# A change to a kernel

A Trainium2 kernel in Tile for eight cores. Each change is traced through the code before it is run; then its result is given, and at the end why.

## The inputs

From the reference program:

~~~python
kernel_name = 'mk_flamingo_gated_d1_seqx_r4_d6f9ee'
~~~

The reference program's inputs, by name, type and shape, before any split over the cores:

~~~text
x: bfloat16 [16, 100, 512]
ctx_512: bfloat16 [16, 361, 128]
g_xattn: bfloat16 [1]
g_ffn: bfloat16 [1]
L0_xattn_Wq: bfloat16 [512, 512]
L0_xattn_Wkv_expand: bfloat16 [1024, 128]
L0_xattn_Wout: bfloat16 [512, 512]
L0_ffn_router_w: bfloat16 [512, 8]
L0_ffn_gate_w: bfloat16 [8, 512, 1024]
L0_ffn_up_w: bfloat16 [8, 512, 1024]
L0_ffn_down_w: bfloat16 [8, 1024, 512]
~~~

## The kernel

This version passes the check below.

~~~python
from contextlib import ExitStack
from concourse import bass, libnrt, mybir
from concourse.kernels.custom_comms.operand import get_peer_info
BF = mybir.dt.bfloat16
F32 = mybir.dt.float32
AF = mybir.ActivationFunctionType
ALU = mybir.AluOpType
AX = mybir.AxisListType
T = 100
H = 512
NH = 16
HD = 32
NE = 8
NI = 1024
C = 128
GROUPS = [list(range(8))]
NEG = -1.0e30
OFF = 200
FW = 520
def input_shard_spec():
    all8 = ("core_a", "core_b", "hbm")
    return {
        "x": (all8, None, None),
        "ctx_512": (all8, None, None),
        "L0_ffn_gate_w": (all8, None, None),
        "L0_ffn_up_w": (all8, None, None),
        "L0_ffn_down_w": (all8, None, None),
    }
def kernel(tc, ins, outs):
    with ExitStack() as st:
        emit(tc, st, ins, outs[0])
def emit(tc, st, ins, out):
    nc = tc.nc
    cst = st.enter_context(tc.sbuf_pool(name="cst", bufs=1))
    wk = st.enter_context(tc.sbuf_pool(name="wk", bufs=2))
    pp_ = st.enter_context(tc.psum_pool(name="ps", bufs=2))
    BUFS = {"tp": 2, "s": 2, "mm": 2, "pr": 2}
    def ps(shape, dt, tag):
        return pp_.tile(shape, dt, name=tag, tag=tag, bufs=BUFS[tag])
    def sb(shape, dt, name):
        return cst.tile(shape, dt, name=name)
    x, ctx = ins["x"], ins["ctx_512"]
    x_sb = sb([T, 2, H], BF, "x_sb")
    ctx_sb = sb([T, 2, 128], BF, "ctx_sb")
    wq_sb = [sb([128, 2, H], BF, f"wq_sb{i}") for i in range(2)]
    wkv_sb = sb([128, 8, 128], BF, "wkv_sb")
    wo_sb = sb([128, 4, H], BF, "wo_sb")
    rw_sb = sb([128, 4, NE], BF, "rw_sb")
    g_sb = sb([128, 2], BF, "g_sb")
    gw = sb([128, 4, NI], BF, "gw")
    uw = sb([128, 4, NI], BF, "uw")
    dw = sb([128, 8, H], BF, "dw")
    wq_v = ins["L0_xattn_Wq"][:, :].rearrange("(o p) f -> p o f", p=128)
    nc.sync.dma_start(out=x_sb[:, 0, :], in_=x[0])
    nc.sync.dma_start(out=wq_sb[0][:], in_=wq_v[:, 0:2])
    nc.sync.dma_start(out=x_sb[:, 1, :], in_=x[1])
    nc.sync.dma_start(out=wq_sb[1][:], in_=wq_v[:, 2:4])
    nc.sync.dma_start(out=wkv_sb[:], in_=ins["L0_xattn_Wkv_expand"][:, :].rearrange("(p o) f -> p o f", p=128))
    nc.sync.dma_start(out=ctx_sb[:], in_=ctx[:, 0:T, :].rearrange("b p f -> p b f"))
    nc.sync.dma_start(out=wo_sb[:], in_=ins["L0_xattn_Wout"][:, :].rearrange("(o p) f -> p o f", p=128))
    nc.sync.dma_start(out=g_sb[:, 0:1], in_=ins["g_xattn"][:].unsqueeze(0).broadcast_to([128, 1]))
    nc.sync.dma_start(out=g_sb[:, 1:2], in_=ins["g_ffn"][:].unsqueeze(0).broadcast_to([128, 1]))
    nc.sync.dma_start(out=rw_sb[:], in_=ins["L0_ffn_router_w"][:, :].rearrange("(o p) f -> p o f", p=128))
    nc.sync.dma_start(out=gw[:], in_=ins["L0_ffn_gate_w"][0].rearrange("(o p) f -> p o f", p=128))
    nc.sync.dma_start(out=uw[:], in_=ins["L0_ffn_up_w"][0].rearrange("(o p) f -> p o f", p=128))
    nc.sync.dma_start(out=dw[:], in_=ins["L0_ffn_down_w"][0].rearrange("(o p) f -> p o f", p=128))
    idn = sb([128, 128], BF, "idn")
    zw = sb([128, 256], BF, "zw")
    warm = sb([128, 1], F32, "warm")
    mask1 = sb([T, 4, T], BF, "mask1")
    q_bd = [sb([128, 4, 4, T], BF, f"q_bd{b}") for b in range(2)]
    selB = sb([116, NH, T], BF, "selB")
    ltri = sb([128, 128], BF, "ltri")
    ones = sb([128, 128], BF, "ones")
    v_aug = sb([T, 2, NH, HD + 1], BF, "v_aug")
    mhalf = sb([T, 2], F32, "mhalf")
    rhsB = [sb([116, T], BF, f"rhsB{b}") for b in range(2)]
    pT = [sb([T, NH, 128], BF, f"pT{b}") for b in range(2)]
    iotaL = sb([T, 2, 8, 16], BF, "iotaL")
    iotaC = sb([128, C], BF, "iotaC")
    rank8 = sb([T, NE], F32, "rank8")
    tg = sb([128, 2], F32, "tg")
    xn = sb([T, 2, H], BF, "xn")
    xnT = sb([128, 4, 2, T], BF, "xnT")
    wqT = sb([128, 4, H], BF, "wqT")
    woT = sb([128, 4, H], BF, "woT")
    wkvT = sb([128, 8, 128], BF, "wkvT")
    ctxT = sb([128, 2, T], BF, "ctxT")
    kT = sb([128, 4, 2, T], BF, "kT")
    cm = sb([128, NE], BF, "cm")
    x2 = sb([T, 2, H], F32, "x2")
    x2b = sb([T, 2, H], BF, "x2b")
    xn2 = sb([T, 2, H], BF, "xn2")
    oh = sb([T, 2, NE], BF, "oh")
    pg = sb([T, 2], F32, "pg")
    tx = [sb([128, 2, FW], BF, f"tx{b}") for b in range(2)]
    rx = [sb([128, 2, FW], BF, f"rx{b}") for b in range(2)]
    ty = [sb([128, 2, H], BF, f"ty{b}") for b in range(2)]
    ry = [sb([128, 2, H], BF, f"ry{b}") for b in range(2)]
    fin = [sb([T, 8, H], BF, f"fin{b}") for b in range(2)]
    selT = [sb([128, 2, T], BF, f"selT{b}") for b in range(2)]
    st.enter_context(tc.manual_schedule(engines={
        mybir.EngineType.PE, mybir.EngineType.Activation, mybir.EngineType.DVE, mybir.EngineType.Pool}))
    def copy(eng, out, in_):
        if eng == "a":
            nc.scalar.copy(out, in_)
        elif eng == "v":
            nc.vector.tensor_copy(out, in_)
        else:
            nc.gpsimd.tensor_copy(out, in_)
    def dummies(t, n, cols=128):
        for _ in range(n):
            nc.tensor.matmul(t, lhsT=zw[:, 0:t.shape[0]], rhs=zw[:, 0:cols], start=True, stop=True, skip_group_check=True)
    nc.vector.memset(zw[:], 0.0)
    nc.vector.memset(idn[:], 0.0)
    nc.vector.memset(selB[:], 0.0)
    nc.vector.memset(q_bd[0][:], 0.0)
    nc.vector.memset(mhalf[:], -0.5)
    nc.scalar.activation(warm[:], zw[:, 0:1], AF.Exp)
    nc.scalar.copy(q_bd[1][:].rearrange("p m j t -> p (m j t)"), zw[:, 0:1].broadcast_to([128, 16 * T]))
    nc.gpsimd.memset(mask1[:], 0.0)
    nc.gpsimd.affine_select(out=idn[:], in_=idn[:], pattern=[[-1, 128]], compare_op=ALU.not_equal, fill=1.0, base=0, channel_multiplier=1)
    nc.gpsimd.affine_select(out=selB[:], in_=selB[:], pattern=[[0, NH], [-1, T]], compare_op=ALU.not_equal, fill=1.0, base=-16, channel_multiplier=1)
    wp = ps([128, 256], F32, "pr")
    dummies(wp[:, 0:128], 30)
    rs = [sb([T, 1], F32, f"rs{b}") for b in range(2)]
    mv = [sb([T, 2], F32, f"mv{b}") for b in range(2)]
    def stats(b, src):
        s_ = wk.tile([T, 6], F32, name="stats")
        nc.vector.bn_stats(s_[:], src)
        nc.vector.bn_aggr(mv[b][:], s_[:])
        nc.vector.tensor_scalar(rs[b][:], mv[b][:, 1:2], 1e-5, None, ALU.add)
        nc.gpsimd.tensor_tensor(rs[b][:], rs[b][:], mhalf[:, 0:1], ALU.pow)
    def norm_in(b):
        nc.vector.tensor_scalar(xn[:, b, :], x_sb[:, b, :], mv[b][:, 0:1], rs[b][:], ALU.subtract, ALU.mult)
    def norm_in_T(b, eng):
        tp = ps([128, 4, T], BF, "tp")
        for k in range(4):
            nc.tensor.transpose(tp[:, k, :], xn[:, b, k * 128:(k + 1) * 128], idn[0:T, 0:T])
        copy(eng, xnT[:, :, b, :], tp[:])
    def wT_group(dst, src, o, eng, tag="tp"):
        tp = ps([128, 4, 128], BF, tag)
        for k in range(4):
            nc.tensor.transpose(tp[:, k, :], src[:, k * 128:(k + 1) * 128], idn[:])
        copy(eng, dst[:, :, o * 128:(o + 1) * 128], tp[:])
    def q_proj(b, engs):
        pq = ps([128, 4, T], F32, "mm")
        for m in range(4):
            for k in range(4):
                nc.tensor.matmul(pq[:, m, :], lhsT=wqT[:, k, m * 128:(m + 1) * 128], rhs=xnT[:, k, b, :], start=(k == 0), stop=(k == 3))
        for j in range(4):
            p0 = 32 * j
            if engs[j] == "a":
                nc.scalar.mul(q_bd[b][p0:p0 + 32, :, j], pq[p0:p0 + 32], HD ** -0.5)
            else:
                nc.vector.tensor_scalar(q_bd[b][p0:p0 + 32, :, j], pq[p0:p0 + 32], HD ** -0.5, None, ALU.mult)
    def wkv_T(hf, eng, tag="tp"):
        tp = ps([128, 4, 128], BF, tag)
        for k in range(4):
            nc.tensor.transpose(tp[:, k, :], wkv_sb[:, hf * 4 + k, :], idn[:])
        copy(eng, wkvT[:].rearrange("l m r -> l (m r)").rearrange("l (p o) -> l o p", o=8)[:, hf * 4:hf * 4 + 4, :], tp[:])
    def ctx_T(eng, tag="tp"):
        tp = ps([128, 2, T], BF, tag)
        for b in range(2):
            nc.tensor.transpose(tp[:, b, :], ctx_sb[:, b, :], idn[0:T, 0:T])
        copy(eng, ctxT[:], tp[:])
    def k_proj(m2, eng):
        pk = ps([128, 2, 2 * T], F32, "mm")
        for i in range(2):
            nc.tensor.matmul(pk[:, i, :], lhsT=wkvT[:, 2 * m2 + i, :], rhs=ctxT[:].rearrange("p b t -> p (b t)"), start=True, stop=True)
        copy(eng, kT[:, 2 * m2:2 * m2 + 2].rearrange("p m b t -> p m (b t)"), pk[:])
    def v_proj(b, eng):
        pv = ps([T, H], F32, "mm")
        nc.tensor.matmul(pv[:], lhsT=ctxT[:, b, :], rhs=wkvT[:, 4:8, :].rearrange("p a b -> p (a b)"), start=True, stop=True)
        copy(eng, v_aug[:, b, :, 0:HD], pv[:].rearrange("p (h d) -> p h d", d=HD))
    stats(0, x_sb[:, 0, :])
    wT_group(wqT, wq_sb[0][:, 0, :], 0, "a", "pr")
    stats(1, x_sb[:, 1, :])
    wT_group(wqT, wq_sb[0][:, 1, :], 1, "a", "pr")
    norm_in(0)
    wT_group(wqT, wq_sb[1][:, 0, :], 2, "a", "s")
    nc.gpsimd.affine_select(out=selB[0:16], in_=selB[0:16], pattern=[[-1, NH], [0, T]], compare_op=ALU.not_equal, fill=1.0, base=0, channel_multiplier=1)
    nc.gpsimd.affine_select(out=mask1[:], in_=mask1[:], pattern=[[0, 4], [-1, T]], compare_op=ALU.is_ge, fill=NEG, base=0, channel_multiplier=1)
    for b in range(2):
        nc.gpsimd.memset(rhsB[b][:], 0.0)
        nc.gpsimd.affine_select(out=rhsB[b][:], in_=rhsB[b][:], pattern=[[1, T]], compare_op=ALU.is_ge, fill=NEG, base=16, channel_multiplier=-1)
    wT_group(wqT, wq_sb[1][:, 1, :], 3, "v", "s")
    norm_in_T(0, "v")
    norm_in(1)
    wkv_T(0, "a", "tp")
    wkv_T(1, "a", "pr")
    ctx_T("v", "s")
    q_proj(0, "vava")
    norm_in_T(1, "v")
    k_proj(0, "v")
    k_proj(1, "a")
    nc.gpsimd.memset(v_aug[:, :, :, HD:HD + 1], 1.0)
    nc.gpsimd.memset(pT[0][:, :, T:128], 0.0)
    nc.gpsimd.memset(pT[1][:, :, T:128], 0.0)
    nc.gpsimd.memset(ones[:], 1.0)
    nc.gpsimd.memset(ltri[:], 1.0)
    nc.gpsimd.affine_select(out=ltri[:], in_=ltri[:], pattern=[[1, 128]], compare_op=ALU.is_gt, fill=0.0, base=0, channel_multiplier=-1)
    nc.gpsimd.iota(rank8[:], pattern=[[-1, NE]], base=8, channel_multiplier=0, allow_small_or_imprecise_dtypes=True)
    nc.gpsimd.iota(iotaL[:], pattern=[[16, 2], [0, 8], [1, 16]], base=-OFF, channel_multiplier=0, allow_small_or_imprecise_dtypes=True)
    nc.gpsimd.iota(iotaC[:], pattern=[[1, C]], base=-OFF, channel_multiplier=0, allow_small_or_imprecise_dtypes=True)
    for b in range(2):
        nc.gpsimd.memset(tx[b][:, :, H:FW], 0.0)
        nc.gpsimd.memset(fin[b][:], 0.0)
    def router_constants():
        pm = ps([128, NE], F32, "mm")
        for k in range(4):
            nc.tensor.matmul(pm[:], lhsT=ones[:], rhs=rw_sb[:, k, :], start=(k == 0), stop=(k == 3))
        nc.vector.tensor_scalar(cm[:], pm[:], -1.0 / H, None, ALU.mult)
    def exchange(dst, src, ns, stream, **kw):
        with tc.collective(replica_groups=GROUPS, shared_outs=[dst], sems=1, stream=stream) as cc:
            (recv,) = cc.sems
            inc = cc.remote_dma_broadcast_einops(dst, src, remote_sem=recv, **kw)
            cc.wait_inc(recv, inc, acquire=[dst], expected_ns=ns)
    def to_rank0(dst, src, stream):
        with tc.collective(replica_groups=GROUPS, shared_outs=[dst[:]], sems=1, stream=stream) as cc:
            (recv,) = cc.sems
            for arm in tc.SwitchCoreId([mybir.EngineType.Pool], n=256):
                me = arm.logical % 8
                first = arm.logical - me
                def physical(rank):
                    p = libnrt.logical_to_physical_core_id(first + rank, arm.node_id_4, trn_type="TRN2")
                    return type(arm.pa).from_phys(p, node_id=arm.node_id_4)
                peer = get_peer_info(arm.pa, physical(0))
                cc.remote_dma(dst[:, me, :], src[:], remote_sem=recv, pid=peer.peer_pid, routing_id=peer.peer_routing_id, dma_engine_mask=peer.peer_dma_mask)
                if me == 0:
                    n = sum(bin(get_peer_info(physical(r), physical(0)).peer_dma_mask).count("1") for r in range(8))
                    cc.wait_inc(recv, n, acquire=[dst[:]], expected_ns=2500)
    negm = [sb([T, NH], BF, f"negm{b}") for b in range(2)]
    o_sb = [sb([T, NH, HD], BF, f"o_sb{b}") for b in range(2)]
    oT = [sb([128, 4, T], BF, f"oT{b}") for b in range(2)]
    x2T = [sb([128, 4, T], BF, f"x2T{b}") for b in range(2)]
    pr = [None, None]
    mx = [sb([T, 8], F32, f"mx{b}") for b in range(2)]
    sel = [sb([T, 2, 8, 16], BF, f"sel{b}") for b in range(2)]
    def s1(b, m):
        p = ps([T, 4, T], F32, "s")
        for j in range(4):
            nc.tensor.matmul(p[:, j, :], lhsT=q_bd[b][:, m, j, :], rhs=kT[:, m, b, :], start=(j == 0), stop=False, skip_group_check=True)
        nc.tensor.matmul(p[:], lhsT=idn[0:T, 0:T], rhs=mask1[:], start=False, stop=True, skip_group_check=True)
        nc.vector.tensor_reduce(negm[b][:, 4 * m:4 * m + 4], p[:], axis=AX.X, op=ALU.max, negate=True)
    def negT(b):
        tp = ps([NH, T], BF, "tp")
        nc.tensor.transpose(tp[:], negm[b][:], idn[0:T, 0:T])
        nc.vector.tensor_copy(rhsB[b][0:NH, :], tp[:])
    def s2(b, m):
        p = ps([T, 4, T], F32, "pr")
        for j in range(4):
            nc.tensor.matmul(p[:, j, :], lhsT=selB[:, 4 * m + j, :], rhs=rhsB[b][:], start=(j == 0), stop=False, skip_group_check=True)
        nc.tensor.matmul(p[:], lhsT=kT[:, m, b, :], rhs=q_bd[b][:, m], start=False, stop=True, skip_group_check=True)
        nc.scalar.activation(pT[b][:, 4 * m:4 * m + 4, 0:T], p[:], AF.Exp)
    def pvn(b, hf):
        po = ps([128, 8, HD + 1], F32, "mm")
        for i in range(8):
            h = hf * 8 + i
            nc.tensor.matmul(po[:, i, :], lhsT=pT[b][:, h, :], rhs=v_aug[:, b, h, :], start=True, stop=True)
        rc = wk.tile([T, 8, 1], F32, name="rc")
        nc.vector.reciprocal(rc[:], po[0:T, :, HD:HD + 1])
        nc.vector.tensor_tensor(o_sb[b][:, hf * 8:hf * 8 + 8, :], po[0:T, :, 0:HD], rc[:].broadcast_to([T, 8, HD]), ALU.mult)
    def o_T(b):
        tp = ps([128, 4, T], BF, "tp")
        of = o_sb[b][:].rearrange("p h d -> p (h d)")
        for k in range(4):
            nc.tensor.transpose(tp[:, k, :], of[:, k * 128:(k + 1) * 128], idn[0:T, 0:T])
        nc.scalar.activation(oT[b][:], tp[:], AF.Copy, scale=tg[:, 0:1])
    def o_res(b, warmers=0):
        pr[b] = ps([T, H], F32, "pr")
        dummies(pr[b][:, 0:128], warmers)
        nc.tensor.matmul(pr[b][:], lhsT=idn[0:T, 0:T], rhs=x_sb[:, b, :], start=True, stop=False)
    def o_proj(b):
        for k in range(4):
            nc.tensor.matmul(pr[b][:], lhsT=oT[b][:, k, :], rhs=woT[:, k, :], start=False, stop=(k == 3))
        nc.scalar.copy(x2b[:, b, :], pr[b][:])
        stats(b, pr[b][:])
    def x2_T(b):
        tp = ps([128, 4, T], BF, "tp")
        for k in range(4):
            nc.tensor.transpose(tp[:, k, :], x2b[:, b, k * 128:(k + 1) * 128], idn[0:T, 0:T])
        nc.scalar.copy(x2T[b][:], tp[:])
    def router(b):
        lg = ps([T, NE], F32, "mm")
        for k in range(4):
            nc.tensor.matmul(lg[:], lhsT=x2T[b][:, k, :], rhs=rw_sb[:, k, :], start=(k == 0), stop=False)
            nc.tensor.matmul(lg[:], lhsT=x2T[b][:, k, :], rhs=cm[:], start=False, stop=(k == 3))
        nc.vector.max(mx[b][:], lg[:])
        cand = wk.tile([T, NE], F32, name="cand")
        nc.vector.scalar_tensor_tensor(cand[:], lg[:], mx[b][:, 0:1], rank8[:], ALU.is_equal, ALU.mult)
        mx2 = wk.tile([T, 8], F32, name="mx2")
        nc.vector.max(mx2[:], cand[:])
        nc.vector.tensor_scalar(oh[:, b, :], cand[:], mx2[:, 0:1], None, ALU.is_equal)
    def norm2(b):
        nc.vector.tensor_scalar(xn2[:, b, :], pr[b][:], mv[b][:, 0:1], rs[b][:], ALU.subtract, ALU.mult)
    def keep_x2(b):
        nc.scalar.copy(x2[:, b, :], pr[b][:])
    def place(b):
        pp = ps([T, NE], F32, "mm")
        nc.tensor.matmul(pp[:], lhsT=ltri[0:T, 0:T], rhs=oh[:, b, :], start=True, stop=True)
        pv = wk.tile([T, NE], F32, name="pv")
        nc.vector.scalar_tensor_tensor(pv[:], oh[:, b, :], -float(OFF), pp[:], ALU.mult, ALU.add)
        for h in range(2):
            nc.vector.tensor_tensor(sel[b][:, h], iotaL[:, h], pv[:].unsqueeze(2).broadcast_to([T, 8, 16]), ALU.is_equal)
    def dispatch(b):
        sf = sel[b][:].rearrange("p h e a -> p h (e a)")
        for h in range(2):
            pd = ps([128, H], F32, "s")
            nc.tensor.matmul(pd[:], lhsT=sf[:, h, :], rhs=xn2[:, b, :], start=True, stop=True)
            copy("av"[h], tx[b][:, h, 0:H], pd[:])
        pf = ps([128, 2], F32, "mm")
        for h in range(2):
            nc.tensor.matmul(pf[:, h:h + 1], lhsT=sf[:, h, :], rhs=ones[0:T, 0:1], start=True, stop=True)
        nc.scalar.copy(tx[b][:, :, H:H + 1], pf[:].unsqueeze(2))
        exchange(rx[b][:], tx[b][:], 2500, "d", rearrange="R (S a) h f -> S (R a) h f")
    def after(b):
        sf = sel[b][:].rearrange("p h e a -> p h (e a)")
        th = wk.tile([T, 1], F32, name="th")
        nc.vector.tensor_scalar(th[:], mx[b][:, 0:1], rs[b][:], 0.5, ALU.mult, ALU.mult)
        nc.scalar.activation(th[:], th[:], AF.Tanh)
        nc.vector.tensor_scalar(th[:], th[:], 0.5, 0.5, ALU.mult, ALU.add)
        nc.vector.tensor_tensor(pg[:, b:b + 1], th[:], tg[0:T, 1:2], ALU.mult)
        tp = ps([128, 2, T], BF, "tp")
        for h in range(2):
            nc.tensor.transpose(tp[:, h, :], sf[:, h, :], idn[0:T, 0:T])
        nc.vector.tensor_copy(selT[b][:], tp[:])
    sel2 = [sb([128, 2, C], BF, f"selC{b}") for b in range(2)]
    xgT = [sb([128, 4, C], BF, f"xgT{b}") for b in range(2)]
    sT = [sb([128, 2, 128], BF, f"sT{b}") for b in range(2)]
    hT = [sb([128, 8, C], BF, f"hT{b}") for b in range(2)]
    y = [sb([C, H], BF, f"y{b}") for b in range(2)]
    def m_place(b, warmers=0):
        fl = rx[b][:, :, H]
        pp = ps([128, 128], F32, "mm")
        dummies(pp[:], warmers)
        nc.tensor.matmul(pp[:, 0:2], lhsT=ltri[:], rhs=fl, start=True, stop=False, skip_group_check=True)
        nc.tensor.matmul(pp[:, 1:2], lhsT=ones[:], rhs=rx[b][:, 0, H:H + 1], start=False, stop=True, skip_group_check=True)
        pv = wk.tile([128, 2], F32, name="pv2")
        nc.vector.scalar_tensor_tensor(pv[:], fl, -float(OFF), pp[:, 0:2], ALU.mult, ALU.add)
        for h in range(2):
            nc.vector.tensor_scalar(sel2[b][:, h, :], iotaC[:], pv[:, h:h + 1], None, ALU.is_equal)
    def m_gather(b, warmers=0):
        for u in range(2):
            xg = ps([128, 2, C], F32, "mm")
            if u == 0:
                dummies(xg[:, 0, :], warmers)
            for i in range(2):
                f = 2 * u + i
                for h in range(2):
                    nc.tensor.matmul(xg[:, i, :], lhsT=rx[b][:, h, f * 128:(f + 1) * 128], rhs=sel2[b][:, h, :], start=(h == 0), stop=(h == 1))
            copy("va"[u], xgT[b][:, 2 * u:2 * u + 2], xg[:])
    def m_selT(b):
        tp = ps([128, 2, 128], BF, "tp")
        for h in range(2):
            nc.tensor.transpose(tp[:, h, :], sel2[b][:, h, :], idn[:])
        nc.vector.tensor_copy(sT[b][:], tp[:])
    def m_up(b, q):
        tag = "s" if q == 0 else "pr"
        g_ps = ps([128, 4, C], F32, tag)
        u_ps = ps([128, 4, C], F32, tag)
        for (w, p_) in ((gw, g_ps), (uw, u_ps)):
            for i in range(4):
                it = q * 4 + i
                for f in range(4):
                    nc.tensor.matmul(p_[:, i, :], lhsT=w[:, f, it * 128:(it + 1) * 128], rhs=xgT[b][:, f, :], start=(f == 0), stop=(f == 3))
        sg = wk.tile([128, 4, C], F32, name="sg")
        nc.scalar.activation(sg[:], g_ps[:], AF.Silu)
        nc.vector.tensor_tensor(hT[b][:, q * 4:q * 4 + 4, :], sg[:], u_ps[:], ALU.mult)
    def m_down(b, u):
        cols = slice(u * 256, u * 256 + 256)
        y_ps = ps([C, 256], F32, "mm")
        for it in range(8):
            nc.tensor.matmul(y_ps[:], lhsT=hT[b][:, it, :], rhs=dw[:, it, cols], start=(it == 0), stop=(it == 7))
        copy("va"[u], y[b][:, cols], y_ps[:])
    def m_return(b, u):
        cols = slice(u * 256, u * 256 + 256)
        for h in range(2):
            pe = ps([128, 256], F32, "s" if u == 0 else "pr")
            nc.tensor.matmul(pe[:], lhsT=sT[b][:, h, :], rhs=y[b][:, cols], start=True, stop=True)
            copy("av"[h], ty[b][:, h, cols], pe[:])
        if u == 1:
            exchange(ry[b][:], ty[b][:], 2500, "r", rearrange="R (S a) h f -> S (R a) h f")
    def m_unsort(b, warmers=0):
        pz = ps([T, H], F32, "mm")
        dummies(pz[:, 0:128], warmers)
        for h in range(2):
            nc.tensor.matmul(pz[:], lhsT=selT[b][:, h, :], rhs=ry[b][:, h, :], start=(h == 0), stop=(h == 1))
        z = wk.tile([T, H], BF, name="z")
        nc.vector.scalar_tensor_tensor(z[:], pz[:], pg[:, b:b + 1], x2[:, b, :], ALU.mult, ALU.add)
        to_rank0(fin[b], z, "f")
        nc.sync.dma_start(out=out[:, :, :].rearrange("(r b) t f -> b t r f", b=2)[b], in_=fin[b][:])
    s1(0, 0)
    s1(0, 1)
    q_proj(1, "aaaa")
    s1(0, 2)
    s1(0, 3)
    v_proj(0, "a")
    nc.scalar.activation(tg[:], g_sb[:], AF.Tanh)
    negT(0)
    s1(1, 0)
    s2(0, 0)
    s1(1, 1)
    s2(0, 1)
    v_proj(1, "a")
    s1(1, 2)
    s2(0, 2)
    s1(1, 3)
    s2(0, 3)
    wT_group(woT, wo_sb[:, 0, :], 0, "a")
    wT_group(woT, wo_sb[:, 1, :], 1, "a")
    negT(1)
    pvn(0, 0)
    pvn(0, 1)
    s2(1, 0)
    s2(1, 1)
    wT_group(woT, wo_sb[:, 2, :], 2, "v")
    wT_group(woT, wo_sb[:, 3, :], 3, "v")
    o_T(0)
    s2(1, 2)
    s2(1, 3)
    nc.scalar.activation(warm[0:T, :], x_sb[:, 0, 0:1], AF.Silu)
    o_res(0)
    router_constants()
    o_proj(0)
    pvn(1, 0)
    pvn(1, 1)
    x2_T(0)
    norm2(0)
    o_T(1)
    o_res(1)
    router(0)
    o_proj(1)
    place(0)
    keep_x2(0)
    dispatch(0)
    x2_T(1)
    router(1)
    norm2(1)
    place(1)
    m_place(0, 6)
    m_gather(0)
    dispatch(1)
    after(0)
    m_up(0, 0)
    after(1)
    keep_x2(1)
    m_selT(0)
    m_up(0, 1)
    m_place(1)
    m_gather(1)
    m_down(0, 0)
    m_down(0, 1)
    m_return(0, 0)
    m_up(1, 0)
    m_return(0, 1)
    m_up(1, 1)
    m_selT(1)
    m_unsort(0)
    m_down(1, 0)
    m_down(1, 1)
    m_return(1, 0)
    m_return(1, 1)
    m_unsort(1, 24)
~~~

## The check

Each version is built for the chip and then run in the instruction-level simulator with its race detector on. The run must end, and the outputs must be finite and agree with the reference within bounds. A version can fail by a data race, a semaphore race, a deadlock, NaN or inf, wrong values, a read of memory that it has not written, or a refusal by the build. The simulator fills memory that was never written with NaN and refuses most reads of bytes that still belong to an earlier tile. Tile gives a tile its slot at its first write; tiles of one tag take their slots in the order in which the code first writes them, while other ready work may be reordered; a deadlock over slots is found when the kernel is built.

## Change 1, to the kernel above

~~~diff
--- before.py
+++ after.py
@@ -97,7 +97,7 @@
     rx = [sb([128, 2, FW], BF, f"rx{b}") for b in range(2)]
     ty = [sb([128, 2, H], BF, f"ty{b}") for b in range(2)]
     ry = [sb([128, 2, H], BF, f"ry{b}") for b in range(2)]
-    fin = [sb([T, 8, H], BF, f"fin{b}") for b in range(2)]
+    fin = [[sb([T, 8, 256], BF, f"fin{b}{u}") for u in range(2)] for b in range(2)]
     selT = [sb([128, 2, T], BF, f"selT{b}") for b in range(2)]
     st.enter_context(tc.manual_schedule(engines={
         mybir.EngineType.PE, mybir.EngineType.Activation, mybir.EngineType.DVE, mybir.EngineType.Pool}))
@@ -123,6 +123,7 @@
     nc.gpsimd.affine_select(out=selB[:], in_=selB[:], pattern=[[0, NH], [-1, T]], compare_op=ALU.not_equal, fill=1.0, base=-16, channel_multiplier=1)
     wp = ps([128, 256], F32, "pr")
     dummies(wp[:, 0:128], 30)
+    nmr = [sb([T, 1], F32, f"nmr{b}") for b in range(2)]
     rs = [sb([T, 1], F32, f"rs{b}") for b in range(2)]
     mv = [sb([T, 2], F32, f"mv{b}") for b in range(2)]
     def stats(b, src):
@@ -144,16 +145,19 @@
             nc.tensor.transpose(tp[:, k, :], src[:, k * 128:(k + 1) * 128], idn[:])
         copy(eng, dst[:, :, o * 128:(o + 1) * 128], tp[:])
     def q_proj(b, engs):
-        pq = ps([128, 4, T], F32, "mm")
-        for m in range(4):
-            for k in range(4):
-                nc.tensor.matmul(pq[:, m, :], lhsT=wqT[:, k, m * 128:(m + 1) * 128], rhs=xnT[:, k, b, :], start=(k == 0), stop=(k == 3))
-        for j in range(4):
-            p0 = 32 * j
-            if engs[j] == "a":
-                nc.scalar.mul(q_bd[b][p0:p0 + 32, :, j], pq[p0:p0 + 32], HD ** -0.5)
-            else:
-                nc.vector.tensor_scalar(q_bd[b][p0:p0 + 32, :, j], pq[p0:p0 + 32], HD ** -0.5, None, ALU.mult)
+        for u in range(2):
+            pq = ps([128, 2, T], F32, "mm")
+            for i in range(2):
+                m = 2 * u + i
+                for k in range(4):
+                    nc.tensor.matmul(pq[:, i, :], lhsT=wqT[:, k, m * 128:(m + 1) * 128], rhs=xnT[:, k, b, :], start=(k == 0), stop=(k == 3))
+            for j in range(4):
+                p0 = 32 * j
+                dst = q_bd[b][p0:p0 + 32, 2 * u:2 * u + 2, j]
+                if engs[u] == "a":
+                    nc.scalar.mul(dst, pq[p0:p0 + 32], HD ** -0.5)
+                else:
+                    nc.vector.tensor_scalar(dst, pq[p0:p0 + 32], HD ** -0.5, None, ALU.mult)
     def wkv_T(hf, eng, tag="tp"):
         tp = ps([128, 4, 128], BF, tag)
         for k in range(4):
@@ -165,7 +169,7 @@
             nc.tensor.transpose(tp[:, b, :], ctx_sb[:, b, :], idn[0:T, 0:T])
         copy(eng, ctxT[:], tp[:])
     def k_proj(m2, eng):
-        pk = ps([128, 2, 2 * T], F32, "mm")
+        pk = ps([128, 2, 2 * T], F32, "s")
         for i in range(2):
             nc.tensor.matmul(pk[:, i, :], lhsT=wkvT[:, 2 * m2 + i, :], rhs=ctxT[:].rearrange("p b t -> p (b t)"), start=True, stop=True)
         copy(eng, kT[:, 2 * m2:2 * m2 + 2].rearrange("p m b t -> p m (b t)"), pk[:])
@@ -176,24 +180,25 @@
     stats(0, x_sb[:, 0, :])
     wT_group(wqT, wq_sb[0][:, 0, :], 0, "a", "pr")
     stats(1, x_sb[:, 1, :])
-    wT_group(wqT, wq_sb[0][:, 1, :], 1, "a", "pr")
     norm_in(0)
+    wT_group(wqT, wq_sb[0][:, 1, :], 1, "v", "pr")
     wT_group(wqT, wq_sb[1][:, 0, :], 2, "a", "s")
+    wT_group(wqT, wq_sb[1][:, 1, :], 3, "v", "s")
+    norm_in_T(0, "v")
+    norm_in(1)
+    wkv_T(0, "a", "tp")
+    wkv_T(1, "a", "pr")
+    ctx_T("v", "pr")
     nc.gpsimd.affine_select(out=selB[0:16], in_=selB[0:16], pattern=[[-1, NH], [0, T]], compare_op=ALU.not_equal, fill=1.0, base=0, channel_multiplier=1)
     nc.gpsimd.affine_select(out=mask1[:], in_=mask1[:], pattern=[[0, 4], [-1, T]], compare_op=ALU.is_ge, fill=NEG, base=0, channel_multiplier=1)
     for b in range(2):
         nc.gpsimd.memset(rhsB[b][:], 0.0)
         nc.gpsimd.affine_select(out=rhsB[b][:], in_=rhsB[b][:], pattern=[[1, T]], compare_op=ALU.is_ge, fill=NEG, base=16, channel_multiplier=-1)
-    wT_group(wqT, wq_sb[1][:, 1, :], 3, "v", "s")
-    norm_in_T(0, "v")
-    norm_in(1)
-    wkv_T(0, "a", "tp")
-    wkv_T(1, "a", "pr")
-    ctx_T("v", "s")
-    q_proj(0, "vava")
-    norm_in_T(1, "v")
+    q_proj(0, "va")
     k_proj(0, "v")
     k_proj(1, "a")
+    norm_in_T(1, "v")
+    wT_group(woT, wo_sb[:, 0, :], 0, "a")
     nc.gpsimd.memset(v_aug[:, :, :, HD:HD + 1], 1.0)
     nc.gpsimd.memset(pT[0][:, :, T:128], 0.0)
     nc.gpsimd.memset(pT[1][:, :, T:128], 0.0)
@@ -205,7 +210,6 @@
     nc.gpsimd.iota(iotaC[:], pattern=[[1, C]], base=-OFF, channel_multiplier=0, allow_small_or_imprecise_dtypes=True)
     for b in range(2):
         nc.gpsimd.memset(tx[b][:, :, H:FW], 0.0)
-        nc.gpsimd.memset(fin[b][:], 0.0)
     def router_constants():
         pm = ps([128, NE], F32, "mm")
         for k in range(4):
@@ -216,9 +220,8 @@
             (recv,) = cc.sems
             inc = cc.remote_dma_broadcast_einops(dst, src, remote_sem=recv, **kw)
             cc.wait_inc(recv, inc, acquire=[dst], expected_ns=ns)
-    def to_rank0(dst, src, stream):
-        with tc.collective(replica_groups=GROUPS, shared_outs=[dst[:]], sems=1, stream=stream) as cc:
-            (recv,) = cc.sems
+    def to_rank0(b, src):
+        with tc.collective(replica_groups=GROUPS, shared_outs=[fin[b][0][:], fin[b][1][:]], sems=2, stream="f") as cc:
             for arm in tc.SwitchCoreId([mybir.EngineType.Pool], n=256):
                 me = arm.logical % 8
                 first = arm.logical - me
@@ -226,10 +229,12 @@
                     p = libnrt.logical_to_physical_core_id(first + rank, arm.node_id_4, trn_type="TRN2")
                     return type(arm.pa).from_phys(p, node_id=arm.node_id_4)
                 peer = get_peer_info(arm.pa, physical(0))
-                cc.remote_dma(dst[:, me, :], src[:], remote_sem=recv, pid=peer.peer_pid, routing_id=peer.peer_routing_id, dma_engine_mask=peer.peer_dma_mask)
+                for u in range(2):
+                    cc.remote_dma(fin[b][u][:, me, :], src[u][:], remote_sem=cc.sems[u], pid=peer.peer_pid, routing_id=peer.peer_routing_id, dma_engine_mask=peer.peer_dma_mask)
                 if me == 0:
                     n = sum(bin(get_peer_info(physical(r), physical(0)).peer_dma_mask).count("1") for r in range(8))
-                    cc.wait_inc(recv, n, acquire=[dst[:]], expected_ns=2500)
+                    for u in range(2):
+                        cc.wait_inc(cc.sems[u], n, acquire=[fin[b][u][:]], expected_ns=2500)
     negm = [sb([T, NH], BF, f"negm{b}") for b in range(2)]
     o_sb = [sb([T, NH, HD], BF, f"o_sb{b}") for b in range(2)]
     oT = [sb([128, 4, T], BF, f"oT{b}") for b in range(2)]
@@ -253,14 +258,18 @@
             nc.tensor.matmul(p[:, j, :], lhsT=selB[:, 4 * m + j, :], rhs=rhsB[b][:], start=(j == 0), stop=False, skip_group_check=True)
         nc.tensor.matmul(p[:], lhsT=kT[:, m, b, :], rhs=q_bd[b][:, m], start=False, stop=True, skip_group_check=True)
         nc.scalar.activation(pT[b][:, 4 * m:4 * m + 4, 0:T], p[:], AF.Exp)
-    def pvn(b, hf):
-        po = ps([128, 8, HD + 1], F32, "mm")
+    po = {}
+    def pv_mm(b, hf):
+        po[hf] = ps([128, 8, HD + 1], F32, "mm")
         for i in range(8):
             h = hf * 8 + i
-            nc.tensor.matmul(po[:, i, :], lhsT=pT[b][:, h, :], rhs=v_aug[:, b, h, :], start=True, stop=True)
+            nc.tensor.matmul(po[hf][:, i, :], lhsT=pT[b][:, h, :], rhs=v_aug[:, b, h, :], start=True, stop=True)
+    def pv_norm(b, hf):
         rc = wk.tile([T, 8, 1], F32, name="rc")
-        nc.vector.reciprocal(rc[:], po[0:T, :, HD:HD + 1])
-        nc.vector.tensor_tensor(o_sb[b][:, hf * 8:hf * 8 + 8, :], po[0:T, :, 0:HD], rc[:].broadcast_to([T, 8, HD]), ALU.mult)
+        nc.vector.reciprocal(rc[:], po[hf][0:T, :, HD:HD + 1])
+        yield
+        nc.vector.tensor_tensor(o_sb[b][:, hf * 8:hf * 8 + 8, :], po[hf][0:T, :, 0:HD], rc[:].broadcast_to([T, 8, HD]), ALU.mult)
+        yield
     def o_T(b):
         tp = ps([128, 4, T], BF, "tp")
         of = o_sb[b][:].rearrange("p h d -> p (h d)")
@@ -275,38 +284,57 @@
         for k in range(4):
             nc.tensor.matmul(pr[b][:], lhsT=oT[b][:, k, :], rhs=woT[:, k, :], start=False, stop=(k == 3))
         nc.scalar.copy(x2b[:, b, :], pr[b][:])
+    def stats2(b):
         stats(b, pr[b][:])
-    def x2_T(b):
+        nc.gpsimd.tensor_tensor(nmr[b][:], mv[b][:, 0:1], rs[b][:], ALU.mult)
+        nc.gpsimd.tensor_scalar(nmr[b][:], nmr[b][:], -1.0, None, ALU.mult)
+    def x2_T(b, warmers=0):
         tp = ps([128, 4, T], BF, "tp")
+        for _ in range(warmers):
+            nc.tensor.transpose(tp[:, 0, :], idn[0:T, :], idn[0:T, 0:T])
         for k in range(4):
             nc.tensor.transpose(tp[:, k, :], x2b[:, b, k * 128:(k + 1) * 128], idn[0:T, 0:T])
         nc.scalar.copy(x2T[b][:], tp[:])
+    lgs = [None, None]
+    def router_mm(b, warmers=0):
+        lg = ps([T, 128], F32, "mm")
+        dummies(lg[:], warmers)
+        lg = lgs[b] = lg[:, 0:NE]
+        for k in range(4):
+            nc.tensor.matmul(lg, lhsT=x2T[b][:, k, :], rhs=rw_sb[:, k, :], start=(k == 0), stop=False)
+            nc.tensor.matmul(lg, lhsT=x2T[b][:, k, :], rhs=cm[:], start=False, stop=(k == 3))
     def router(b):
-        lg = ps([T, NE], F32, "mm")
-        for k in range(4):
-            nc.tensor.matmul(lg[:], lhsT=x2T[b][:, k, :], rhs=rw_sb[:, k, :], start=(k == 0), stop=False)
-            nc.tensor.matmul(lg[:], lhsT=x2T[b][:, k, :], rhs=cm[:], start=False, stop=(k == 3))
-        nc.vector.max(mx[b][:], lg[:])
+        lg = lgs[b]
+        nc.vector.max(mx[b][:], lg)
+        yield
         cand = wk.tile([T, NE], F32, name="cand")
-        nc.vector.scalar_tensor_tensor(cand[:], lg[:], mx[b][:, 0:1], rank8[:], ALU.is_equal, ALU.mult)
+        nc.vector.scalar_tensor_tensor(cand[:], lg, mx[b][:, 0:1], rank8[:], ALU.is_equal, ALU.mult)
+        yield
         mx2 = wk.tile([T, 8], F32, name="mx2")
         nc.vector.max(mx2[:], cand[:])
+        yield
         nc.vector.tensor_scalar(oh[:, b, :], cand[:], mx2[:, 0:1], None, ALU.is_equal)
+        yield
     def norm2(b):
-        nc.vector.tensor_scalar(xn2[:, b, :], pr[b][:], mv[b][:, 0:1], rs[b][:], ALU.subtract, ALU.mult)
+        nc.scalar.activation(xn2[:, b, :], pr[b][:], AF.Identity, bias=nmr[b][:], scale=rs[b][:])
     def keep_x2(b):
         nc.scalar.copy(x2[:, b, :], pr[b][:])
-    def place(b):
-        pp = ps([T, NE], F32, "mm")
-        nc.tensor.matmul(pp[:], lhsT=ltri[0:T, 0:T], rhs=oh[:, b, :], start=True, stop=True)
+    def place(b, warmers=0):
+        pp = ps([T, 128], F32, "mm")
+        dummies(pp[:], warmers)
+        nc.tensor.matmul(pp[:, 0:NE], lhsT=ltri[0:T, 0:T], rhs=oh[:, b, :], start=True, stop=True)
         pv = wk.tile([T, NE], F32, name="pv")
-        nc.vector.scalar_tensor_tensor(pv[:], oh[:, b, :], -float(OFF), pp[:], ALU.mult, ALU.add)
+        nc.vector.scalar_tensor_tensor(pv[:], oh[:, b, :], -float(OFF), pp[:, 0:NE], ALU.mult, ALU.add)
+        yield
         for h in range(2):
             nc.vector.tensor_tensor(sel[b][:, h], iotaL[:, h], pv[:].unsqueeze(2).broadcast_to([T, 8, 16]), ALU.is_equal)
-    def dispatch(b):
+            yield
+    def dispatch(b, warmers=0):
         sf = sel[b][:].rearrange("p h e a -> p h (e a)")
         for h in range(2):
             pd = ps([128, H], F32, "s")
+            if h == 0:
+                dummies(pd[:, 0:128], warmers)
             nc.tensor.matmul(pd[:], lhsT=sf[:, h, :], rhs=xn2[:, b, :], start=True, stop=True)
             copy("av"[h], tx[b][:, h, 0:H], pd[:])
         pf = ps([128, 2], F32, "mm")
@@ -315,12 +343,13 @@
         nc.scalar.copy(tx[b][:, :, H:H + 1], pf[:].unsqueeze(2))
         exchange(rx[b][:], tx[b][:], 2500, "d", rearrange="R (S a) h f -> S (R a) h f")
     def after(b):
+        th = wk.tile([T, 1], F32, name="th")
+        nc.gpsimd.tensor_scalar(th[:], mx[b][:, 0:1], rs[b][:], 0.5, ALU.mult, ALU.mult)
+        nc.scalar.activation(th[:], th[:], AF.Tanh)
+        nc.gpsimd.tensor_scalar(th[:], th[:], 0.5, 0.5, ALU.mult, ALU.add)
+        nc.gpsimd.tensor_tensor(pg[:, b:b + 1], th[:], tg[0:T, 1:2], ALU.mult)
+    def sel_T(b):
         sf = sel[b][:].rearrange("p h e a -> p h (e a)")
-        th = wk.tile([T, 1], F32, name="th")
-        nc.vector.tensor_scalar(th[:], mx[b][:, 0:1], rs[b][:], 0.5, ALU.mult, ALU.mult)
-        nc.scalar.activation(th[:], th[:], AF.Tanh)
-        nc.vector.tensor_scalar(th[:], th[:], 0.5, 0.5, ALU.mult, ALU.add)
-        nc.vector.tensor_tensor(pg[:, b:b + 1], th[:], tg[0:T, 1:2], ALU.mult)
         tp = ps([128, 2, T], BF, "tp")
         for h in range(2):
             nc.tensor.transpose(tp[:, h, :], sf[:, h, :], idn[0:T, 0:T])
@@ -338,8 +367,10 @@
         nc.tensor.matmul(pp[:, 1:2], lhsT=ones[:], rhs=rx[b][:, 0, H:H + 1], start=False, stop=True, skip_group_check=True)
         pv = wk.tile([128, 2], F32, name="pv2")
         nc.vector.scalar_tensor_tensor(pv[:], fl, -float(OFF), pp[:, 0:2], ALU.mult, ALU.add)
+        yield
         for h in range(2):
             nc.vector.tensor_scalar(sel2[b][:, h, :], iotaC[:], pv[:, h:h + 1], None, ALU.is_equal)
+            yield
     def m_gather(b, warmers=0):
         for u in range(2):
             xg = ps([128, 2, C], F32, "mm")
@@ -382,81 +413,98 @@
         if u == 1:
             exchange(ry[b][:], ty[b][:], 2500, "r", rearrange="R (S a) h f -> S (R a) h f")
     def m_unsort(b, warmers=0):
-        pz = ps([T, H], F32, "mm")
-        dummies(pz[:, 0:128], warmers)
-        for h in range(2):
-            nc.tensor.matmul(pz[:], lhsT=selT[b][:, h, :], rhs=ry[b][:, h, :], start=(h == 0), stop=(h == 1))
-        z = wk.tile([T, H], BF, name="z")
-        nc.vector.scalar_tensor_tensor(z[:], pz[:], pg[:, b:b + 1], x2[:, b, :], ALU.mult, ALU.add)
-        to_rank0(fin[b], z, "f")
-        nc.sync.dma_start(out=out[:, :, :].rearrange("(r b) t f -> b t r f", b=2)[b], in_=fin[b][:])
+        z = []
+        for u in range(2):
+            cols = slice(u * 256, u * 256 + 256)
+            pz = ps([T, 256], F32, "mm")
+            if u == 0:
+                dummies(pz[:, 0:128], warmers)
+            for h in range(2):
+                nc.tensor.matmul(pz[:], lhsT=selT[b][:, h, :], rhs=ry[b][:, h, cols], start=(h == 0), stop=(h == 1))
+            z.append(wk.tile([T, 256], BF, name=f"z{u}"))
+            nc.vector.scalar_tensor_tensor(z[u][:], pz[:], pg[:, b:b + 1], x2[:, b, cols], ALU.mult, ALU.add)
+        to_rank0(b, z)
+        for u in range(2):
+            nc.sync.dma_start(out=out[:, :, u * 256:u * 256 + 256].rearrange("(r b) t f -> b t r f", b=2)[b], in_=fin[b][u][:])
+    def run(*gens):
+        gens = list(gens)
+        while gens:
+            for g in list(gens):
+                if next(g, g) is g:
+                    gens.remove(g)
     s1(0, 0)
     s1(0, 1)
-    q_proj(1, "aaaa")
+    wT_group(woT, wo_sb[:, 1, :], 1, "a")
+    q_proj(1, "aa")
     s1(0, 2)
     s1(0, 3)
     v_proj(0, "a")
-    nc.scalar.activation(tg[:], g_sb[:], AF.Tanh)
     negT(0)
     s1(1, 0)
     s2(0, 0)
     s1(1, 1)
     s2(0, 1)
+    s1(1, 2)
     v_proj(1, "a")
-    s1(1, 2)
     s2(0, 2)
     s1(1, 3)
     s2(0, 3)
-    wT_group(woT, wo_sb[:, 0, :], 0, "a")
-    wT_group(woT, wo_sb[:, 1, :], 1, "a")
+    nc.scalar.activation(tg[:], g_sb[:], AF.Tanh)
     negT(1)
-    pvn(0, 0)
-    pvn(0, 1)
+    wT_group(woT, wo_sb[:, 2, :], 2, "v")
+    pv_mm(0, 0)
+    pv_mm(0, 1)
+    run(pv_norm(0, 0), pv_norm(0, 1))
     s2(1, 0)
     s2(1, 1)
-    wT_group(woT, wo_sb[:, 2, :], 2, "v")
     wT_group(woT, wo_sb[:, 3, :], 3, "v")
     o_T(0)
     s2(1, 2)
     s2(1, 3)
     nc.scalar.activation(warm[0:T, :], x_sb[:, 0, 0:1], AF.Silu)
     o_res(0)
+    o_proj(0)
     router_constants()
-    o_proj(0)
-    pvn(1, 0)
-    pvn(1, 1)
-    x2_T(0)
+    pv_mm(1, 0)
+    pv_mm(1, 1)
+    stats2(0)
+    run(pv_norm(1, 0))
+    x2_T(0, 6)
+    router_mm(0, 8)
     norm2(0)
+    run(router(0), pv_norm(1, 1))
     o_T(1)
     o_res(1)
-    router(0)
+    run(place(0, 4))
     o_proj(1)
-    place(0)
+    dispatch(0)
+    stats2(1)
     keep_x2(0)
-    dispatch(0)
-    x2_T(1)
-    router(1)
+    x2_T(1, 2)
+    router_mm(1, 8)
     norm2(1)
-    place(1)
-    m_place(0, 6)
+    run(router(1))
+    after(0)
+    sel_T(0)
+    run(place(1, 4), m_place(0, 4))
     m_gather(0)
     dispatch(1)
-    after(0)
+    after(1)
+    m_selT(0)
     m_up(0, 0)
-    after(1)
     keep_x2(1)
-    m_selT(0)
+    sel_T(1)
+    run(m_place(1))
     m_up(0, 1)
-    m_place(1)
     m_gather(1)
     m_down(0, 0)
+    m_selT(1)
     m_down(0, 1)
     m_return(0, 0)
+    m_return(0, 1)
     m_up(1, 0)
-    m_return(0, 1)
+    m_unsort(0)
     m_up(1, 1)
-    m_selT(1)
-    m_unsort(0)
     m_down(1, 0)
     m_down(1, 1)
     m_return(1, 0)
~~~

### Trace

1. Hunks in order.
 - `fin` becomes four tiles `[T, 8, 256]`, with the same total bytes. `nmr` adds two `[T,1]` tiles.
 - `q_proj` uses two "mm" tiles `[128,2,T]`. `k_proj` moves to tag "s" and `ctx_T` to "pr".
 - The set-up is reordered. The `fin` memset goes.
 - `to_rank0` takes two semaphores.
 - `pvn` splits into `pv_mm` and the generator `pv_norm`. `stats2`, `router_mm`, `after` and `sel_T` are split out.
 - `norm2` moves to ScalarE. Warmers are added to `x2_T`, `router_mm` and `place`.
 - `m_unsort` works in two 256-column halves. `run` interleaves generators, and the main order changes.

2. `q_proj` shapes: with u=0, `q_bd[b][p0:p0+32, 0:2, j]` is [32,2,100], and `pq[p0:p0+32]` is [32,2,100]. With u=1, m is 2 and 3. `engs` "va" is indexed by u, and "aa" gives ScalarE for both. Each pq is 800 bytes, one bank. The four-matmul groups run one after another, so a later start clears only bits of finished columns. The zeroing of `q_bd` still comes earlier, on VectorE for b=0 and on ScalarE for b=1.

3. Do the opening tags block under the fixed engine orders? "pr": wp, wT0, wT1, wkv_T(1), ctx_T. wT1 needs wp, which only TensorE touches. wkv_T(1) needs wT0's ScalarE copy, and ctx_T needs wT1's VectorE copy, which sits after `norm_in(0)`. That norm needs the Pool `pow`, which now stands ahead of the moved `affine_select` calls. "s": wT2, wT3, pk0, pk1, each freed by an earlier copy, then s1 tiles, each freed by its VectorE `tensor_reduce`. "tp": xnT(0), wkv_T(0), xnT(1), woT 0. No circle appears. `mask1`, `selB` and `rhsB` are still built before `s1`, `s2` and `negT` in the code, so the tracked dependences reach the right writer.

4. "mm" in the middle: pm, po[0], po[1] for b=1, then lg0. po[1] takes pm's slot after the `cm` op. lg0 needs po[0], whose reader `run(pv_norm(1, 0))` stands before `router_mm(0, 8)`. The next tile, `place(0)`'s pp, needs po[1] or lg0, both read in `run(router(0), pv_norm(1, 1))`, whose VectorE operations precede. Later come pf0, lg1, pp of `place(1)`, and pp of `m_place(0)`. pf0 is freed by a ScalarE copy and lg1 by `run(router(1))`. This tag does not deadlock.

5. Do the lazy generators pick the wrong `po`? `pv_norm` reads `po[hf]` when it runs. Both b=0 generators are exhausted before `pv_mm(1, 0)` overwrites the dictionary. `next(g, g) is g` is false on a yield of None and true at the end, so all statements are emitted. Two `rc` tiles live at once fit `bufs=2`.

6. Long "pr" holds: pr[0] lives until `keep_x2(0)`, pr[1] until `keep_x2(1)`. `m_up(0, 1)` needs both slots and comes after both. `m_up(0, 0)` uses "s" after `dispatch(1)`. `m_return(0, 1)` takes "pr" after `m_up(0, 1)` is consumed, and before `m_up(1, 1)`.

7. New operands on Pool: `nmr` reads `mv` and `rs`; `after` reads `mx`, `rs`, `th` and `tg`. All are SBUF, so the PSUM ban does not apply. `norm2` computes rs*x + nmr, with nmr = -mean*rs, which equals (x - mean)*rs. The Trainium skill states ACTIVATE is `func(scale * in + bias)` with per-partition pointer operands. `rs` is rewritten by `stats2` before `norm2` and `after` use it.

8. Can Pool order deadlock with the exchanges? `stats2(1)` follows exchange 0, and ScalarE's Tanh of `after(1)` follows exchange 1. Each exchange's send needs only earlier work on every core, so even a blocking receive ends. The ry(0) exchange stands before `m_unsort(0)`, and its sends need only earlier work too.

9. Warmers: `dummies(lg[:])` and `dummies(pp[:])` write [100,128] from `zw[:, 0:100]`, which is zeroed. The real group then starts with `start=True` and overwrites. The `x2_T` warmers transpose `idn[0:T, :]`, [100,128] to [128,100], and `tp[:, 0, :]` is then replaced.

10. `to_rank0`: eight ranks each send `fin[b][u][:, me, :]`, [100,256], to semaphore u, so each semaphore receives the same sum of mask bits, `n`. The two halves do not share a count, so u=1 arrivals cannot meet u=0's wait. The output columns u*256 to u*256+256 cover 512. `z0` and `z1` have separate names with two buffers, and there are two b values.

11. `fin` without its memset: on rank 0, eight me values cover all of [T, 8, 256], and the wait with `acquire=[fin[b][u][:]]` stands before the output DMA. On ranks 1 to 7 nothing arrives, and `in_=fin[b][u][:]` copies never-written bytes to their own `out`. Is that the failure? Before, those ranks wrote zeros there, which cannot agree with the reference, so the comparison must rest on rank 0. The collective names both tiles in `shared_outs`, giving the tile a writer for Tile. No compute engine reads these bytes, only a copy. Whether a DMA carrying NaN on an unchecked rank is refused is not in the printed lines, so this remains the chief risk.

12. Remaining operands: `sel_T` and `m_selT` use "tp" after `sel` and `sel2` are written. `m_unsort(1, 24)` reads `x2` after `keep_x2(1)`, `pg` after `after(1)`, and `selT` after `sel_T(1)`. `tg` is computed before `o_T(0)`. Space grows by two small tiles only.

13. Weighing: order, slots, counts and operands close. The riskiest access is the output DMA of `fin` on ranks 1 to 7; on rank 0 it is closed by `cc.wait_inc(cc.sems[u], n, acquire=[fin[b][u][:]], ...)`. If refused, it would count as a never-written read. The forecast is a pass, with that doubt.

Verdict before the run: it passes the check (chance of passing: 62 in 100).

### Result

The version read memory that it had not written, or went out of bounds.

~~~text
concourse.bass_interp.WorkerFailure: Worker process crashed during simulation: 2 (exit code 1), 3 (exit code 1), 4 (exit code 1), 5 (exit code 1), 6 (exit code 1), 7 (exit code 1), 8 (exit code 1)
Worker 2 raised RuntimeError: Attempt to read data for sbuf tensor fin00_167 (id: 57) accessed memory that's uninitialized
(The other workers' errors are in this exception's `raised`, and on stderr.)
~~~

## Trying a fix

Step 11 found this fault. `fin00` in the message is `fin[0][0]`, read by the output DMA in `m_unsort(0)`; the seven workers 2 to 8 are likely ranks 1 to 7. All four `fin` tiles need the deleted memset back.

~~~diff
--- before.py
+++ after.py
@@ -211,4 +211,6 @@
     for b in range(2):
         nc.gpsimd.memset(tx[b][:, :, H:FW], 0.0)
+        for u in range(2):
+            nc.gpsimd.memset(fin[b][u][:], 0.0)
     def router_constants():
         pm = ps([128, NE], F32, "mm")
~~~

Every core now writes all four tiles before its output DMAs read them. On rank 0 both tiles of each b are in `shared_outs`, so peers' sends should stay behind the memsets, as in the first kernel. No count or space total changes. The remaining risk is a fault that the stopped runs hid, in the second half or in `m_unsort(1, 24)`; it looks small. Chance of passing: 90 in 100.

The patched version passed the check.

The run confirms that the restored memset is enough, with no race reported between it and the remote writes on rank 0; the patched version was not run on a chip. It cures the fault: ranks 1 to 7 now send out defined zeros. It gives up one part of the change, the dropped Pool memset of `fin`. The run tested the four memsets together; the code has the output DMAs of ranks 1 to 7 read all four tiles, so each tile needs its own.

## Why change 1 failed

An output DMA's read of never-written SBUF memory fails on any core, by the check as stated. Before the change, `nc.gpsimd.memset(fin[b][:], 0.0)` wrote the whole tile on all eight ranks. The change drops it, and the remote writes land on rank 0 alone, so on ranks 1 to 7 the output DMA reads bytes that nothing has written.

On a chip the copy would run and put leftover SBUF bytes in the outputs of ranks 1 to 7, while rank 0 is complete (not run). Whether anyone uses those outputs is not printed.

The trace in hindsight. Step 11 found the exact place and let it go. It asked of ranks 1 to 7, "Is that the failure?", then answered with "No compute engine reads these bytes, only a copy" and "Whether a DMA carrying NaN on an unchecked rank is refused is not in the printed lines". The check as printed refuses "a read of memory that it has not written" and makes no exception for DMAs or ranks, so the deciding rule was on the page. Its inference that the comparison must rest on rank 0 answers a question of values, not one of unwritten bytes. The claim that `shared_outs` gives the tile a writer covers dependence tracking only; no bytes land on ranks 1 to 7. Step 13 then ranked this certain event as a doubt.

Step 10's count is right for rank 0, the only rank where slices land and the only arm that announces `n`. On the other arms the join after the switch pads the count up to `n`, so on ranks 1 to 7 the output DMA's wait is met although no byte has been written. By default `cc.wait_inc` holds later accesses of the acquired buffers, not an engine.

The patched version passed with the rest of the change in place, which bears out the orders, slots and operands that steps 2 to 7 closed.

To carry over. When a change drops a memset from a buffer that remote writes fill on one rank only, list each rank's writers and every read outside the rank switch, output DMAs included. A rank whose result may not matter still fails on an output DMA's read of unwritten SBUF bytes.
